# A change to a kernel

A Trainium2 kernel in Tile. Each change is traced through the code before it is run; then its result is given, and at the end why.

## The inputs

From the reference program:

~~~python
kernel_name = 'mk_cond_resid_d1_seqx_r2_324d77'
_drawn_inputs = setup_inputs
def setup_inputs(seed: int=0):
    np.random.seed(seed)
    _w = jnp.asarray
    def _rec_inputs():
        import jax
        import jax.numpy as jnp
        _rk = jax.random.key(seed)
        x = 7.22e-05 + 1 * jax.random.normal(jax.random.fold_in(_rk, 1), (16, 512, 1024), jnp.float32)
        _lenS = 512 - jax.random.randint(jax.random.fold_in(_rk, 7), (16,), 0, max(1, 512 // 4) + 1, jnp.int32)
        _lenS2 = 512 - jax.random.randint(jax.random.fold_in(_rk, 8), (16,), 0, max(1, 512 // 4) + 1, jnp.int32)
        cond_2048 = jax.random.bernoulli(jax.random.fold_in(_rk, 11), 0.5063, (16, 1024)).astype(jnp.float32)
        return (x, cond_2048)
    x, cond_2048 = _rec_inputs()
    def _L0_cond_setup():
        import jax, jax.numpy as jnp
        import numpy as np
        NH = 8
        NEG = -1e+30
        key = jax.random.key(seed)
        k1, k2, k3, k4 = jax.random.split(key, 4)
        B, D, T = (4, 512, 1024)
        x = jax.random.normal(k1, (B, D, T), dtype=jnp.float32)
        mask = jax.random.randint(k2, (B, T), 0, 2).astype(jnp.float32)
        lim = float(np.sqrt(6.0 / (D + D)))
        Wq = jax.random.uniform(k3, (D, D), dtype=jnp.float32, minval=-lim, maxval=lim)
        Wo = jax.random.uniform(k4, (D, D), dtype=jnp.float32, minval=-lim, maxval=lim)
        return {'x': x, 'mask': mask, 'Wq': Wq, 'Wo': Wo}
    _L0_cond_all = _L0_cond_setup()
    _L0_cond_in = {k: v for k, v in _L0_cond_all.items() if k in ('Wq', 'Wo')}
    del _L0_cond_all
    return {'x': x, 'cond_2048': cond_2048, 'L0_cond_Wq': _L0_cond_in['Wq'], 'L0_cond_Wo': _L0_cond_in['Wo']}
def setup_inputs(seed=0):
    import zlib
    import numpy as np
    out = dict(_drawn_inputs(seed))
    spreads = {}
    factors = {}
    for name, (base, spread) in spreads.items():
        noise = np.random.default_rng([zlib.crc32(name.encode()), seed]).standard_normal(out[name].shape)
        drawn = base * np.exp(spread * noise) if base else spread * noise
        out[name] = jnp.asarray(drawn.astype(out[name].dtype))
    for name, factor in factors.items():
        out[name] = (out[name] * factor).astype(out[name].dtype)
    return out
~~~

## The kernel

This version passes the check below. Parts that the changes do not touch are left out, as marked.

~~~python
from contextlib import ExitStack
import numpy as np
import concourse.bacc as bacc
import concourse.bass as bass
import concourse.tile as tile
from concourse import mybir
from concourse.bass_utils import run_bass_kernel_spmd
from concourse.masks import make_identity
F32 = mybir.dt.float32
F32R = mybir.dt.float32r
F16 = mybir.dt.float16
I32 = mybir.dt.int32
AF = mybir.ActivationFunctionType
ALU = mybir.AluOpType
AX = mybir.AxisListType
PS = bass.MemoryType.PSUM
P = 128
D = 512
T = 1024
H = 8
DK = 64
NP = H // 2
DC = D // P
TB = T // P
SCALE = 0.125
NEG = -1.0e30
C = 544
CT = C - 512
CH = C // 2
# ... lines 30 to 35 stand in the diff
    def __init__(self, ctx, tc, x, x_nat, mask_t, wq_t, wo_t, out):
        self.tc, self.nc = tc, tc.nc
        self.x, self.x_nat, self.out = x, x_nat, out
        self.B = x.shape[0] // T
# ... lines 40 to 168 stand in the diff
            nc.gpsimd.memset(t[:, :, CM + 1:].bitcast(F32), 0.0)
        self.vt = []
        for k in range(2):
# ... lines 172 to 203 stand in the diff
            s["ms"] = self.sb([P, DC], F32, "ms", 2)
        t = self.sb([P, T], F32, "xm", 2)
        nc.sync.dma_start(out=t, in_=self.x_nat[b, c * P:(c + 1) * P, :])
        nc.scalar.activation(t, t, AF.Copy, scale=1.0 / T, accum_out=s["ms"][:, c:c + 1])
    def xsplit(self, dst, src):
        nc = self.nc
        nc.vector.tensor_copy(self.xh[dst], src)
        nc.vector.tensor_tensor(self.xl[dst], src, self.xh[dst].bitcast(F32), ALU.subtract)
    def xt(self, b, c):
        nc, s = self.nc, self.st[b]
        if c < DC:
            pt = self.pm([P, 4, P])
            for k in range(4):
                nc.tensor.transpose(pt[:, k, :], s["xa"][k][:, c * P:(c + 1) * P], self.ident)
            self.xsplit((slice(None), c, slice(0, 512)), pt.rearrange("p k t -> p (k t)"))
        else:
            pt = self.pm([P, DC, CT])
            for k in range(DC):
                nc.tensor.transpose(pt[:, k, :], s["xt"][:CT, k * P:(k + 1) * P], self.ident[:CT, :CT])
            self.xsplit((slice(None), slice(None), slice(512, C)), pt)
            self.xsplit((slice(None), slice(None), CM), s["ms"])
    def query(self, b, e, g):
# ... lines 226 to 228 left out
        cols = slice(0, CH) if g == 0 else slice(CH, CQ)
# ... lines 230 to 232 left out
        for c in range(DC):
            for w, xx in ((wh, self.xh), (wh, self.xl), (wl, self.xh)):
                nc.tensor.matmul(pq, lhsT=w[:, c, e * P:(e + 1) * P], rhs=xx[:, c, cols],
                                 start=(k == 0), stop=(k == 3 * DC - 1))
                k += 1
        nc.scalar.copy(s["q"][:, e, cols], pq)
    def qsplit(self, b, e):
        nc, s = self.nc, self.st[b]
        q = s["q"][:, e, :C]
        nc.vector.tensor_tensor(q[:, NMIN:], q[:, NMIN:], s["hr"], ALU.mult)
        hl = self.sb([P, 2, C], F16, "hl", 1)
        nc.vector.tensor_copy(hl[:, 0, :], q)
        nc.vector.tensor_tensor(hl[:, 1, :], q, hl[:, 0, :], ALU.subtract)
        xx = self.sb([P, 4, C], F16, "xx", 5)
        lo, up = slice(0, DK), slice(DK, P)
        nc.sync.dma_start(out=xx[lo, 0:2, :], in_=hl[lo, :, :])
        nc.sync.dma_start(out=xx[up, 0, :], in_=hl[lo, 1, :])
        nc.sync.dma_start(out=xx[up, 1, :], in_=hl[lo, 0, :])
        nc.sync.dma_start(out=xx[lo, 2:4, :], in_=hl[up, :, :])
        nc.sync.dma_start(out=xx[up, 2, :], in_=hl[up, 1, :])
        nc.sync.dma_start(out=xx[up, 3, :], in_=hl[up, 0, :])
# ... lines 254 to 317 stand in the diff
            s["z"] = self.sb([P, H, 4], F32, "z", 2)
            s["zt"] = self.sb([P, 2], F32, "zt", 2)
        if i is None:
            pt = self.ps_s.tile([P, 2, 512], F32, tag="s", name="pss")
            for a in range(2):
                for g in range(2):
                    for r in range(HG):
                        xx, k = s["xx"][2 * p + r // 2], r % 2
                        nc.tensor.matmul(pt[r * CT:(r + 1) * CT, g, :CH], lhsT=xx[:, 2 * k, 512:C],
# ... lines 327 to 333 stand in the diff
        xx = s["xx"][p]
        for k in range(2):
            h = 2 * p + k
            pt = self.ps_s.tile([P, 2, 512], F32, tag="s", name="pss")
            for a in range(2):
                for g in range(2):
                    nc.tensor.matmul(pt[:, g, :CH], lhsT=xx[:, 2 * k, i * P:(i + 1) * P],
# ... lines 341 to 347 stand in the diff
        nc, s = self.nc, self.st[b]
        if i == 0:
            s["pav"] = self.ps_av.tile([P, 2, 512], F32, tag="av", name="pav")
        for g in range(2):
            for k in range(2):
                if i < 4:
                    v, e = s["v"][p][:, i, k * DK:(k + 1) * DK], ps[k]
                else:
                    v, e = s["vt"][:, 2 * p + k, :], s["pt"][p // 2]
# ... lines 357 to 445 stand in the diff
        S = [(p, i) for p in range(NP) for i in range(4)]
# ... lines 447 to 477 stand in the diff
            done, pos = 0.0, 0
            for st, (p, i) in enumerate(S):
                for f in free.get(st, []):
                    f()
                ps = self.scores(b, p, i)
                for f in todo:
                    f()
                goal = total * (st + 1) / N
                while pos < len(misc) and (done + misc[pos][0] / 2 <= goal or st == N - 1):
                    misc[pos][1]()
                    done += misc[pos][0]
                    pos += 1
                todo = []
                if i is not None:
                    todo = [L(self.attend, b, p, i, ps)]
                if (i == 3 and p % 2) or i is None:
# ... lines 494 to 501 stand in the diff
def general_batch(tc, pools, consts, b, x, mask, out):
    nc = tc.nc
    big, wrk, small, ps_s, ps_t, ps_o = pools
    ident, wq, wo = consts
    bs = bass.ds(b, 1)
    xt = big.tile([P, TB, D], F32, name="g_xt")
    nc.sync.dma_start(out=xt, in_=x[bs].rearrange("o (j p) d -> p (o j) d", p=P))
    cm = big.tile([P, T], F32, name="g_cm")
    nc.scalar.dma_start(out=cm, in_=mask[bs].broadcast_to([P, T]))
    rm = small.tile([P, TB], F32, name="g_rm")
    with nc.allow_non_contiguous_dma(reason="mask by token"):
        nc.scalar.dma_start(out=rm, in_=mask[bs].rearrange("o (j p) -> p (o j)", p=P))
    neg = big.tile([P, T], F32, name="g_neg")
    nc.vector.tensor_scalar(neg, cm, -1.0, -NEG, ALU.add, ALU.mult)
    xT = big.tile([P, DC, T], F32, name="g_xT")
    for c in range(DC):
        for g in range(2):
            pt = ps_t.tile([P, 4, P], F32, name="g_pt")
            for k in range(4):
                nc.tensor.transpose(pt[:, k, :], xt[:, 4 * g + k, c * P:(c + 1) * P], ident)
            nc.vector.tensor_copy(xT[:, c, g * 512:(g + 1) * 512], pt.rearrange("p k t -> p (k t)"))
    qT = big.tile([P, DC, T], F32, name="g_qT")
# ... lines 524 to 531 left out
    for j in range(TB):
        pt = ps_t.tile([P, 4, P], F32, name="g_pt")
# ... lines 534 to 536 left out
    for i in range(TB):
        ctx = wrk.tile([P, D], F32, name="g_ctx")
        for h in range(H):
# ... lines 540 to 558 left out
            for g in range(2):
                pt = ps_t.tile([P, 4, P], F32, name="g_pt")
# ... lines 561 to 569 left out
        pt = ps_t.tile([P, 4, P], F32, name="g_pt")
# ... lines 571 to 573 left out
        po = ps_o.tile([P, 512], F32, name="g_po")
# ... lines 575 to 578 left out
        nc.sync.dma_start(out=out[bs, i * P:(i + 1) * P, :].rearrange("o p d -> (o p) d"), in_=ot)
def general(tc, x, mask, wq_t, wo_t, out, B):
    nc = tc.nc
    xb = x.rearrange("(b t) d -> b t d", t=T)
    ob = out.rearrange("(b t) d -> b t d", t=T)
    with ExitStack() as c:
        pool = lambda name, bufs, **k: c.enter_context(tc.tile_pool(name=name, bufs=bufs, **k))
        k = pool("g_k", 1)
        pools = (pool("g_big", 1), pool("g_wrk", 2), pool("g_small", 4),
                 pool("g_pss", 1, space=PS), pool("g_pst", 2, space=PS), pool("g_pso", 2, space=PS))
        ident = k.tile([P, P], F32, name="g_ident")
        make_identity(nc, ident)
        wq = k.tile([P, DC, D], F32, name="g_wq")
        nc.sync.dma_start(out=wq, in_=wq_t.rearrange("(c p) e -> p c e", p=P))
        wo = k.tile([P, DC, D], F32, name="g_wo")
        nc.scalar.dma_start(out=wo, in_=wo_t.rearrange("(c p) e -> p c e", p=P))
        with tc.For_i(0, B, 1) as b:
            general_batch(tc, pools, (ident, wq, wo), b, xb, mask, ob)
def attention_kernel(tc, x, x_nat, mask_t, mask, wq_t, wo_t, out):
    nc = tc.nc
    B = x.shape[0] // T
# ... lines 600 to 608 stand in the diff
    return {
        "x_in": np.ascontiguousarray(np.transpose(x, (0, 2, 1))).reshape(B * T, D),
        "x_nat_in": np.ascontiguousarray(x),
        "mask_t_in": np.ascontiguousarray(np.transpose(cond_2048.reshape(B, TB, P), (2, 0, 1))),
        "mask_in": np.ascontiguousarray(cond_2048),
        "wq_in": np.ascontiguousarray(np.transpose(L0_cond_Wq)),
        "wo_in": np.ascontiguousarray(np.transpose(L0_cond_Wo)),
    }
def kernel(x, cond_2048, L0_cond_Wq, L0_cond_Wo):
    nc = bacc.Bacc("TRN2", target_bir_lowering=False, num_devices=1)
    arrays = arrays_of(x, cond_2048, L0_cond_Wq, L0_cond_Wo)
    aps = [nc.dram_tensor(n, a.shape, mybir.dt.from_np(a.dtype), kind="ExternalInput").ap() for n, a in arrays.items()]
    out = nc.dram_tensor("y_out", arrays["x_in"].shape, F32, kind="ExternalOutput").ap()
# ... lines 622 to 624 left out
    B, d, t = x.shape
    return np.ascontiguousarray(np.transpose(r.results[0]["y_out"].reshape(B, t, d), (0, 2, 1)))
~~~

## The check

Each version is built for the chip and then run in the instruction-level simulator with its race detector on. The run must end, and the outputs must be finite and agree with the reference within bounds. A version can fail by a data race, a semaphore race, a deadlock, NaN or inf, wrong values, a read of memory that it has not written, or a refusal by the build. The simulator fills memory that was never written with NaN and refuses most reads of bytes that still belong to an earlier tile. Tile gives a tile its slot at its first write; tiles of one tag take their slots in the order in which the code first writes them, while other ready work may be reordered; a deadlock over slots is found when the kernel is built.

## Change 1, to the kernel above

~~~diff
--- before.py
+++ after.py
@@ -30,6 +30,8 @@
 CQ = C + 2
 CM = C
 HG = H // 2
+CR = C + CT
+NB = TB + 1
 NMIN = 384
 MMAX = 60.0
 class Fast:
@@ -40,129 +42,60 @@
         pool = lambda name, bufs, **k: ctx.enter_context(tc.tile_pool(name=name, bufs=bufs, **k))
         self.const = pool("const", 1)
         self.one = pool("one", 1)
+        self.dram = pool("dram", 8, space=bass.MemoryType.DRAM)
         self.ps_s = pool("ps_s", 2, space=PS)
         self.ps_av = pool("ps_av", 1, space=PS)
         self.ps_m = pool("ps_m", 2, space=PS)
         self.st = {}
-        self.setup(mask_t, wq_t, wo_t)
+        self.scatters = []
+        self.w = {}
+        self.src = {"q": wq_t, "o": wo_t}
+        self.setup(mask_t)
     def sb(self, shape, dt, tag, bufs=1):
         return self.one.tile(shape, dt, tag=tag, bufs=bufs, name=tag)
     def pm(self, shape):
         return self.ps_m.tile(shape, F32, tag="m", name="pm")
-    def setup(self, mask_t, wq_t, wo_t):
+    def setup(self, mask_t):
         nc, const = self.nc, self.const
         B = self.B
-        NC = B * TB
-        fixed = lambda name, shape, dt=F32: const.tile(shape, dt, name=name)
-        mt = fixed("mt", [P, B, TB])
-        nc.sync.dma_start(out=mt, in_=mask_t)
-        self.ident = fixed("ident", [P, P])
-        make_identity(nc, self.ident)
-        self.ones8 = fixed("ones8", [H, P])
-        nc.vector.memset(self.ones8, 1.0)
-        tri = fixed("tri", [P, P], F16)
-        nc.vector.memset(tri, 1.0)
-        nc.gpsimd.affine_select(out=tri, in_=tri, pattern=[[1, P]], compare_op=ALU.is_gt, fill=0.0,
+        fixed = self.fixed = lambda name, shape, dt=F32: const.tile(shape, dt, name=name)
+        self.mt = fixed("mt", [P, B, TB])
+        nc.sync.dma_start(out=self.mt, in_=mask_t)
+        self.tri = fixed("tri", [P, P], F16)
+        nc.vector.memset(self.tri, 1.0)
+        nc.gpsimd.affine_select(out=self.tri, in_=self.tri, pattern=[[1, P]], compare_op=ALU.is_gt, fill=0.0,
                                 base=0, channel_multiplier=-1)
-        on16 = fixed("on16", [P, P], F16)
-        nc.vector.memset(on16, 1.0)
+        self.on16 = fixed("on16", [P, P], F16)
+        nc.vector.memset(self.on16, 1.0)
         def iota(name, shape, pattern, base=0, mult=0, dt=F32):
             t = fixed(name, shape, dt)
             nc.gpsimd.iota(t, pattern=pattern, base=base, channel_multiplier=mult,
                            allow_small_or_imprecise_dtypes=True)
             return t
-        tok = iota("tok", [P, TB], [[P, TB]], 0, 1)
-        kk = iota("kk", [P, TB - 1], [[P, TB - 1]], P, 0)
-        io8 = iota("io8", [P, TB], [[1, TB]], 0, 0)
+        self.tok = iota("tok", [P, TB], [[P, TB]], 0, 1)
+        self.kk = iota("kk", [P, NB - 1], [[P, NB - 1]], P, 0)
+        self.ionb = iota("ionb", [P, NB], [[1, NB]], 0, 0)
         self.io128 = iota("io128", [P, P], [[1, P]], 0, 0, F16)
-        slot4 = iota("slot4", [P, 4], [[P, 4]], 0, 1)
+        self.ident = fixed("ident", [P, P])
+        make_identity(nc, self.ident)
+        self.slot4 = iota("slot4", [P, 4], [[P, 4]], 0, 1)
         self.row = iota("row", [P, C - NMIN], [[1, C - NMIN]], NMIN, 0)
-        self.id4 = fixed("id4", [P, CT])
-        nc.vector.tensor_tensor(self.id4, self.ident[:, 0:CT], self.ident[:, CT:2 * CT], ALU.add)
-        nc.vector.tensor_tensor(self.id4, self.id4, self.ident[:, 2 * CT:3 * CT], ALU.add)
-        nc.vector.tensor_tensor(self.id4, self.id4, self.ident[:, 3 * CT:], ALU.add)
-        quad = fixed("quad", [P, HG])
-        nc.vector.tensor_reduce(quad, self.ident.rearrange("p (r t) -> p r t", r=HG), AX.X, ALU.add)
-        self.qsel = fixed("qsel", [P, HG, DK])
-        nc.vector.tensor_copy(self.qsel, quad.unsqueeze(2).broadcast_to([P, HG, DK]))
-        self.hsel = fixed("hsel", [H, HG, CT])
-        h4 = fixed("h4", [H, HG])
-        nc.vector.tensor_tensor(h4, self.ident[:H, 0:HG], self.ident[:H, HG:H], ALU.add)
-        nc.vector.tensor_copy(self.hsel, h4.unsqueeze(2).broadcast_to([H, HG, CT]))
-        self.dsel = fixed("dsel", [H, H + 2])
-        nc.vector.tensor_copy(self.dsel[:, :H], self.ident[:H, :H])
-        nc.vector.tensor_reduce(self.dsel[:, H:], self.ident[:H, :H].rearrange("h (g r) -> h g r", g=2), AX.X, ALU.add)
-        mb = self.sb([P, B, TB], F32, "v", 6)
-        nc.vector.tensor_scalar(mb, mt, 0.5, None, ALU.is_gt)
-        mh = self.sb([P, B, TB], F16, "v", 6)
-        nc.vector.tensor_copy(mh, mb)
-        pr = self.pm([P, B, TB])
-        nc.tensor.matmul(pr, lhsT=tri, rhs=mh, start=True, stop=False)
-        for s in range(1, TB):
-            nc.tensor.matmul(pr[:, :, s:], lhsT=on16, rhs=mh[:, :, :TB - s], start=False, stop=(s == TB - 1))
-        pn = self.pm([P, B])
-        for j in range(TB):
-            nc.tensor.matmul(pn, lhsT=on16, rhs=mh[:, :, j], start=(j == 0), stop=(j == TB - 1))
         self.n = fixed("n", [P, B])
-        nc.vector.tensor_copy(self.n, pn)
-        base = self.sb([P, B, TB], F32, "v", 6)
-        nc.vector.tensor_tensor(base, tok.unsqueeze(1).broadcast_to([P, B, TB]), pr, ALU.subtract)
-        nc.vector.tensor_tensor(base, base, self.n.unsqueeze(2).broadcast_to([P, B, TB]), ALU.add)
-        slot = self.sb([P, B, TB], F32, "v", 6)
-        nc.vector.tensor_tensor(slot, pr, base, ALU.subtract)
-        nc.vector.tensor_tensor(slot, slot, mb, ALU.mult)
-        nc.vector.tensor_tensor(slot, slot, base, ALU.add)
-        slf = slot.rearrange("p b j -> p (b j)")
-        ge = self.sb([P, NC, TB - 1], F32, "q")
-        nc.vector.tensor_tensor(ge, slf.unsqueeze(2).broadcast_to([P, NC, TB - 1]),
-                                kk.unsqueeze(1).broadcast_to([P, NC, TB - 1]), ALU.is_ge)
-        hi = self.sb([P, NC], F32, "v", 6)
-        nc.vector.tensor_reduce(hi, ge, AX.X, ALU.add)
-        self.lo = fixed("lo", [P, NC], F16)
-        nc.vector.scalar_tensor_tensor(self.lo, hi, -float(P), slf, ALU.mult, ALU.add)
-        oh = self.sb([P, NC, TB], F32, "xm", 2)
-        nc.vector.tensor_tensor(oh, hi.unsqueeze(2).broadcast_to([P, NC, TB]),
-                                io8.unsqueeze(1).broadcast_to([P, NC, TB]), ALU.is_equal)
-        self.oht = fixed("oht", [P, B, TB, TB], F16)
-        tj = tok.unsqueeze(2).broadcast_to([P, TB, TB])
-        for b in range(B):
-            nc.vector.tensor_tensor(self.oht[:, b], oh[:, b * TB:(b + 1) * TB, :], tj, ALU.mult)
+        self.lo = fixed("lo", [P, B, TB], F16)
+        self.oht = fixed("oht", [P, B, TB, NB], F16)
         self.hit = fixed("hit", [P, B, 4])
-        nc.vector.tensor_tensor(self.hit, slot4.unsqueeze(1).broadcast_to([P, B, 4]),
-                                self.n.unsqueeze(2).broadcast_to([P, B, 4]), ALU.is_lt)
-        tslot = fixed("tslot", [P, 1])
-        junk = self.sb([P, CT], F32, "v", 6)
-        nc.vector.tensor_tensor(junk, self.id4, self.row[:, 512 - NMIN:], ALU.mult)
-        nc.vector.tensor_reduce(tslot, junk, AX.X, ALU.add)
         self.hit_t = fixed("hit_t", [P, B])
-        nc.vector.tensor_scalar(self.hit_t, self.n, tslot, None, ALU.is_gt)
         self.npad = fixed("npad", [P, B])
-        nc.vector.tensor_scalar(self.npad, self.n, -1.0, float(C), ALU.mult, ALU.add)
         self.ok = fixed("ok", [P, B])
-        t1 = fixed("t1", [P, B])
-        nc.vector.tensor_scalar(self.ok, self.n, float(NMIN), None, ALU.is_ge)
-        nc.vector.tensor_scalar(t1, self.n, float(C), None, ALU.is_le)
-        nc.vector.tensor_tensor(self.ok, self.ok, t1, ALU.mult)
-        eq = self.sb([P, B, TB], F32, "v", 6)
-        nc.vector.tensor_tensor(eq, mt, mb, ALU.is_equal)
-        eqs = fixed("eqs", [P, B])
-        nc.vector.tensor_reduce(eqs, eq, AX.X, ALU.add)
-        eqh = fixed("eqh", [P, B], F16)
-        nc.vector.tensor_copy(eqh, eqs)
-        pe = self.pm([P, B])
-        nc.tensor.matmul(pe, lhsT=on16, rhs=eqh, start=True, stop=True)
-        nc.vector.tensor_scalar(t1, pe, float(T), None, ALU.is_equal)
-        nc.vector.tensor_tensor(self.ok, self.ok, t1, ALU.mult)
-        self.w = {}
-        for name, src in (("q", wq_t), ("o", wo_t)):
-            hi = fixed("w" + name + "h", [P, DC, D], F32R)
-            lo = fixed("w" + name + "l", [P, DC, D], F32R)
-            for c in range(DC):
-                raw = self.sb([P, D], F32, "xa", 13)
-                nc.scalar.dma_start(out=raw, in_=src[c * P:(c + 1) * P, :])
-                nc.vector.tensor_copy(hi[:, c, :], raw)
-                nc.vector.tensor_tensor(lo[:, c, :], raw, hi[:, c, :].bitcast(F32), ALU.subtract)
-            self.w[name] = hi, lo
+    def setup2(self):
+        nc, fixed = self.nc, self.fixed
+        self.ones4 = fixed("ones4", [HG, P])
+        nc.vector.memset(self.ones4, 1.0)
+        self.hsel = fixed("hsel", [HG, HG, CT])
+        nc.vector.tensor_copy(self.hsel, self.ident[:HG, :HG].unsqueeze(2).broadcast_to([HG, HG, CT]))
+        self.dsel = fixed("dsel", [HG, HG + 1])
+        nc.vector.tensor_copy(self.dsel[:, :HG], self.ident[:HG, :HG])
+        nc.vector.memset(self.dsel[:, HG:], 1.0)
         self.xh = fixed("xh", [P, DC, CQ], F32R)
         self.xl = fixed("xl", [P, DC, CQ], F32R)
         for t in (self.xh, self.xl):
@@ -172,32 +105,119 @@
             t = fixed(f"vt{k}", [P, H, DK])
             nc.gpsimd.memset(t, 0.0)
             self.vt.append(t)
+        self.tslot = fixed("tslot", [P, 1])
+        t = self.sb([P, P], F32, "v", 6)
+        nc.vector.tensor_tensor(t.rearrange("p (r t) -> p r t", r=HG), self.ident.rearrange("p (r t) -> p r t", r=HG),
+                                self.row[:, 512 - NMIN:].unsqueeze(1).broadcast_to([P, HG, CT]), ALU.mult)
+        nc.vector.tensor_reduce(self.tslot, t, AX.X, ALU.add)
+    def weights(self, name, src):
+        nc = self.nc
+        hi = self.fixed("w" + name + "h", [P, DC, D], F32R)
+        lo = self.fixed("w" + name + "l", [P, DC, D], F32R)
+        for c in range(DC):
+            raw = self.sb([P, D], F32, "xa", 13)
+            nc.scalar.dma_start(out=raw, in_=src[c * P:(c + 1) * P, :])
+            nc.vector.tensor_copy(hi[:, c, :], raw)
+            nc.vector.tensor_tensor(lo[:, c, :], raw, hi[:, c, :].bitcast(F32), ALU.subtract)
+        self.w[name] = hi, lo
+    def slots(self, b0, b1):
+        nc = self.nc
+        B = b1 - b0
+        NC = B * TB
+        bs = slice(b0, b1)
+        n = self.n[:, bs]
+        mb = self.sb([P, B, TB], F32, "v", 6)
+        nc.vector.tensor_scalar(mb, self.mt[:, bs], 0.5, None, ALU.is_gt)
+        mh = self.sb([P, B, TB], F16, "v", 6)
+        nc.vector.tensor_copy(mh, mb)
+        pr = self.pm([P, B, TB])
+        nc.tensor.matmul(pr, lhsT=self.tri, rhs=mh, start=True, stop=False)
+        for s in range(1, TB):
+            nc.tensor.matmul(pr[:, :, s:], lhsT=self.on16, rhs=mh[:, :, :TB - s], start=False, stop=(s == TB - 1))
+        pn = self.pm([P, B])
+        for j in range(TB):
+            nc.tensor.matmul(pn, lhsT=self.on16, rhs=mh[:, :, j], start=(j == 0), stop=(j == TB - 1))
+        nc.vector.tensor_copy(n, pn)
+        base = self.sb([P, B, TB], F32, "v", 6)
+        nc.vector.tensor_tensor(base, self.tok.unsqueeze(1).broadcast_to([P, B, TB]), pr, ALU.subtract)
+        nc.vector.tensor_tensor(base, base, n.unsqueeze(2).broadcast_to([P, B, TB]), ALU.add)
+        slot = self.sb([P, NC], F32, "v", 6)
+        s3 = slot.rearrange("p (b j) -> p b j", j=TB)
+        nc.vector.tensor_tensor(s3, pr, base, ALU.subtract)
+        nc.vector.tensor_tensor(s3, s3, mb, ALU.mult)
+        nc.vector.tensor_tensor(s3, s3, base, ALU.add)
+        far = self.sb([P, NC], F32, "v", 6)
+        nc.vector.tensor_scalar(far, slot, float(CR), float(640 - CR), ALU.is_ge, ALU.mult)
+        nc.vector.tensor_tensor(slot, slot, far, ALU.add)
+        ge = self.sb([P, NC, NB - 1], F32, "q")
+        nc.vector.tensor_tensor(ge, slot.unsqueeze(2).broadcast_to([P, NC, NB - 1]),
+                                self.kk.unsqueeze(1).broadcast_to([P, NC, NB - 1]), ALU.is_ge)
+        hi = self.sb([P, NC], F32, "v", 6)
+        nc.vector.tensor_reduce(hi, ge, AX.X, ALU.add)
+        nc.vector.scalar_tensor_tensor(self.lo[:, bs].rearrange("p b j -> p (b j)"), hi, -float(P), slot, ALU.mult, ALU.add)
+        oh = self.sb([P, NC, NB], F32, "q")
+        nc.vector.tensor_tensor(oh, hi.unsqueeze(2).broadcast_to([P, NC, NB]),
+                                self.ionb.unsqueeze(1).broadcast_to([P, NC, NB]), ALU.is_equal)
+        for b in range(B):
+            nc.vector.tensor_tensor(self.oht[:, b0 + b], oh[:, b * TB:(b + 1) * TB, :],
+                                    self.tok.unsqueeze(2).broadcast_to([P, TB, NB]), ALU.mult)
+    def facts(self, b0, b1):
+        nc = self.nc
+        B = b1 - b0
+        bs = slice(b0, b1)
+        n, ok = self.n[:, bs], self.ok[:, bs]
+        nc.vector.tensor_tensor(self.hit[:, bs], self.slot4.unsqueeze(1).broadcast_to([P, B, 4]),
+                                n.unsqueeze(2).broadcast_to([P, B, 4]), ALU.is_lt)
+        nc.vector.tensor_scalar(self.hit_t[:, bs], n, self.tslot, None, ALU.is_gt)
+        nc.vector.tensor_scalar(self.npad[:, bs], n, -1.0, float(C), ALU.mult, ALU.add)
+        t = self.sb([P, B], F32, "v", 6)
+        nc.vector.tensor_scalar(ok, n, float(NMIN), None, ALU.is_ge)
+        nc.vector.tensor_scalar(t, n, float(C), None, ALU.is_le)
+        nc.vector.tensor_tensor(ok, ok, t, ALU.mult)
+        mb = self.sb([P, B, TB], F32, "v", 6)
+        nc.vector.tensor_scalar(mb, self.mt[:, bs], 0.5, None, ALU.is_gt)
+        nc.vector.tensor_tensor(mb, self.mt[:, bs], mb, ALU.is_equal)
+        e = self.sb([P, B], F32, "v", 6)
+        nc.vector.tensor_reduce(e, mb, AX.X, ALU.add)
+        eh = self.sb([P, B], F16, "v", 6)
+        nc.vector.tensor_copy(eh, e)
+        pe = self.pm([P, B])
+        nc.tensor.matmul(pe, lhsT=self.on16, rhs=eh, start=True, stop=True)
+        nc.vector.tensor_scalar(t, pe, float(T), None, ALU.is_equal)
+        nc.vector.tensor_tensor(ok, ok, t, ALU.mult)
     def index(self, b):
         nc = self.nc
-        s = self.st[b] = {"xa": [], "xx": [], "v": [], "c": []}
+        s = self.st[b] = {"xa": [], "xx": [], "v": [], "c": [], "nm": [], "corr": [], "rd": []}
         ol = self.sb([P, TB, P], F16, "tmp", 2)
-        lo = self.lo[:, b * TB:(b + 1) * TB]
+        lo = self.lo[:, b]
         nc.vector.tensor_tensor(ol, self.io128.unsqueeze(1).broadcast_to([P, TB, P]),
                                 lo.unsqueeze(2).broadcast_to([P, TB, P]), ALU.is_equal)
-        pi = self.pm([P, TB])
+        pi = self.pm([P, NB])
         for j in range(TB):
             nc.tensor.matmul(pi, lhsT=ol[:, j, :], rhs=self.oht[:, b, j, :], start=(j == 0), stop=(j == TB - 1))
-        s["idx"] = self.sb([P, TB], I32, "idx", 4)
+        s["idx"] = self.sb([P, NB], I32, "idx", 6)
         nc.vector.tensor_scalar(s["idx"], pi, float(b * T), None, ALU.add)
+        if b % 2:
+            o = self.st[b - 1]
+            s["two"] = o["two"] = self.sb([P, 2], I32, "two", 3)
+            for k, i in enumerate((o["idx"], s["idx"])):
+                nc.vector.tensor_copy(s["two"][k * 64:(k + 1) * 64, 0:1], i[:64, 4:5])
+                nc.vector.tensor_copy(s["two"][k * 64:(k + 1) * 64, 1:2], i[:64, 8:9])
         s["hr"] = self.sb([P, C - NMIN], F32, "hr", 2)
         nc.vector.tensor_scalar(s["hr"], self.row, self.n[:, b:b + 1], None, ALU.is_lt)
         s["nh"] = self.sb([P, C - NMIN], F32, "nh", 3)
         nc.vector.tensor_scalar(s["nh"], self.row, self.n[:, b:b + 1], None, ALU.is_ge)
-    def rows(self, b, j, tile, n=P):
-        s = self.st[b]
+    def rows(self, idx, tile):
+        n = idx.shape[0]
         self.nc.gpsimd.indirect_dma_start(out=tile[:n], out_offset=None, in_=self.x,
-                                          in_offset=bass.IndirectOffsetOnAxis(ap=s["idx"][:n, j:j + 1], axis=0))
+                                          in_offset=bass.IndirectOffsetOnAxis(ap=idx, axis=0))
         return tile
     def gather(self, b, j):
+        s = self.st[b]
         if j < 4:
-            self.st[b]["xa"].append(self.rows(b, j, self.sb([P, D], F32, "xa", 13)))
+            s["xa"].append(self.rows(s["idx"][:, j:j + 1], self.sb([P, D], F32, "xa", 13)))
         else:
-            self.st[b]["xt"] = self.rows(b, 4, self.sb([P, D], F32, "xt", 1), CT)
+            s["xt"] = self.rows(s["idx"][:CT, 4:5], self.sb([P, D], F32, "xt"))
     def mean(self, b, c):
         nc, s = self.nc, self.st[b]
         if c == 0:
@@ -254,64 +274,75 @@
         s["xx"].append(xx)
     def squares(self, v, dst):
         nc = self.nc
-        sq = self.sb([P, H, DK], F32, "tmp", 2)
+        sq = self.sb([P, H, DK], F32, "tmp", 2)[:, :v.shape[1]]
         nc.vector.tensor_tensor(sq, v, v, ALU.mult)
         nc.vector.tensor_reduce(dst, sq, AX.X, ALU.add)
     def value(self, b, e):
         nc, s = self.nc, self.st[b]
         if e == 0:
-            s["sd"] = self.sb([P, DC + 1, H], F32, "sd")
+            s["sd"] = self.sb([P, DC, H], F32, "sd")
         pv = self.pm([P, 4, P])
-        if e < DC:
-            for k in range(4):
-                nc.tensor.transpose(pv[:, k, :], s["q"][:, e, k * P:(k + 1) * P], self.ident)
-            v = self.sb([P, 4, P], F32, "v", 6)
-            nc.scalar.copy(v, pv)
-            s["v"].append(v)
-            self.squares(v.rearrange("p k (h d) -> p (k h) d", h=2), s["sd"][:, e, :])
-        else:
+        for k in range(4):
+            nc.tensor.transpose(pv[:, k, :], s["q"][:, e, k * P:(k + 1) * P], self.ident)
+        v = self.sb([P, 4, P], F32, "v", 6)
+        nc.scalar.copy(v, pv)
+        s["v"].append(v)
+        self.squares(v.rearrange("p k (h d) -> p (k h) d", h=2), s["sd"][:, e, :])
+    def value_tail(self, b, g):
+        nc, s = self.nc, self.st[b]
+        if g == 0:
             s["vt"] = self.vt[b % 2]
-            for k in range(DC):
-                nc.tensor.transpose(pv[:CT, k, :], s["q"][:, k, 512:C], self.ident)
-            for h in range(H):
-                r = h % HG * CT
-                src, dst = pv[:CT, h // 2, h % 2 * DK:h % 2 * DK + DK], s["vt"][r:r + CT, h, :]
-                nc.vector.tensor_copy(dst, src) if h % 2 else nc.scalar.copy(dst, src)
-            self.squares(s["vt"], s["sd"][:, DC, :])
-            s["mq"] = self.sb([P, DC], F32, "mq", 3)
-            nc.vector.tensor_copy(s["mq"], s["q"][:, :, CM])
-    def shift(self, b):
-        nc, s = self.nc, self.st[b]
-        sm = self.sb([P, H], F32, "sm", 2)
+            s["sdt"] = self.sb([P, H], F32, "sdt")
+        hs = slice(HG * g, HG * g + HG)
+        pv = self.pm([P, 2, P])
+        for k in range(2):
+            nc.tensor.transpose(pv[:CT, k, :], s["q"][:, 2 * g + k, 512:C], self.ident)
+        for r in range(HG):
+            src, dst = pv[:CT, r // 2, r % 2 * DK:r % 2 * DK + DK], s["vt"][r * CT:(r + 1) * CT, HG * g + r, :]
+            nc.vector.tensor_copy(dst, src) if r % 2 else nc.scalar.copy(dst, src)
+        self.squares(s["vt"][:, hs, :], s["sdt"][:, hs])
+    def shift(self, b, g):
+        nc, s = self.nc, self.st[b]
+        hs = slice(HG * g, HG * g + HG)
+        sm = self.sb([P, HG], F32, "sm", 2)
         nc.vector.tensor_reduce(sm.rearrange("p (e h) -> p e h", h=2),
-                                s["sd"][:, :DC, :].rearrange("p e (k h) -> p e h k", h=2), AX.X, ALU.max)
-        nc.vector.tensor_tensor(sm, sm, s["sd"][:, DC, :], ALU.max)
-        pt = self.pm([H, P])
+                                s["sd"][:, 2 * g:2 * g + 2, :].rearrange("p e (k h) -> p e h k", h=2), AX.X, ALU.max)
+        nc.vector.tensor_tensor(sm, sm, s["sdt"][:, hs], ALU.max)
+        pt = self.pm([HG, P])
         nc.tensor.transpose(pt, sm, self.ident)
-        m8 = self.sb([H, 1], F32, "m8", 2)
-        nc.vector.tensor_reduce(m8, pt, AX.X, ALU.max)
-        dg = self.sb([H, H + 2], F32, "dg", 2)
-        nc.vector.tensor_scalar(dg, self.dsel, m8, -SCALE, ALU.mult, ALU.mult)
-        pb = self.pm([P, H + 2])
-        nc.tensor.matmul(pb[:, :H], lhsT=self.ones8, rhs=dg[:, :H], start=True, stop=True)
-        nc.tensor.matmul(pb[:, H:], lhsT=self.hsel.rearrange("h r t -> h (r t)"), rhs=dg[:, H:], start=True, stop=True)
-        s["nm"] = self.sb([P, H + 2], F32, "nm", 2)
-        nc.vector.tensor_copy(s["nm"], pb)
-        okm = self.sb([P, H], F32, "okm")
-        nc.vector.tensor_scalar(okm, s["nm"][:, :H], -MMAX, None, ALU.is_ge)
+        m = self.sb([HG, 1], F32, "m", 2)
+        nc.vector.tensor_reduce(m, pt, AX.X, ALU.max)
+        dg = self.sb([HG, HG + 1], F32, "dg", 2)
+        nc.vector.tensor_scalar(dg, self.dsel, m, -SCALE, ALU.mult, ALU.mult)
+        pb = self.pm([P, HG + 1])
+        nc.tensor.matmul(pb[:, :HG], lhsT=self.ones4, rhs=dg[:, :HG], start=True, stop=True)
+        nc.tensor.matmul(pb[:, HG:], lhsT=self.hsel.rearrange("h r t -> h (r t)"), rhs=dg[:, HG:], start=True, stop=True)
+        nm = self.sb([P, HG + 1], F32, "nm", 4)
+        nc.vector.tensor_copy(nm, pb)
+        okm = self.sb([P, HG], F32, "okm")
+        nc.vector.tensor_scalar(okm, nm[:, :HG], -MMAX, None, ALU.is_ge)
         ok1 = self.sb([P, 1], F32, "ok1")
         nc.vector.tensor_reduce(ok1, okm, AX.X, ALU.min)
         nc.vector.tensor_tensor(self.ok[:, b:b + 1], self.ok[:, b:b + 1], ok1, ALU.mult)
-        s["corr"] = self.sb([P, H + 2], F32, "corr", 3)
-        nc.scalar.activation(s["corr"], s["nm"], AF.Exp)
-        nc.vector.tensor_scalar(s["corr"], s["corr"], self.npad[:, b:b + 1], None, ALU.mult)
+        corr = self.sb([P, HG + 1], F32, "corr", 6)
+        nc.scalar.activation(corr, nm, AF.Exp)
+        nc.vector.tensor_scalar(corr, corr, self.npad[:, b:b + 1], None, ALU.mult)
+        s["nm"].append(nm)
+        s["corr"].append(corr)
+    def means(self, b):
+        nc, s = self.nc, self.st[b]
+        s["mq"] = self.sb([P, DC], F32, "mq", 3)
+        nc.vector.tensor_copy(s["mq"], s["q"][:, :, CM])
     def before(self, b):
         L = lambda f, *a: lambda: f(b, *a)
         u = [(0, L(self.mean, c)) for c in range(DC)]
-        u += [(0.45, L(self.xt, c)) for c in range(DC)] + [(0.2, L(self.xt, DC))]
-        for e in range(DC):
-            u += [(1.37, L(self.query, e, 0)), (1.37, L(self.query, e, 1)), (0, L(self.qsplit, e)), (0.45, L(self.value, e))]
-        return u + [(0.45, L(self.value, DC)), (0.3, L(self.shift))]
+        u += [(0.45, L(self.xt, c)) for c in range(DC)] + [(0.25, L(self.xt, DC))]
+        w = []
+        for g in range(2):
+            for e in (2 * g, 2 * g + 1):
+                w += [(1.37, L(self.query, e, 0)), (1.37, L(self.query, e, 1)), (0, L(self.qsplit, e)), (0.45, L(self.value, e))]
+            w += [(0.25, L(self.value_tail, g)), (0.2, L(self.shift, g))]
+        return u + w[:len(w) // 2], w[len(w) // 2:] + [(0, L(self.means))]
     def scores(self, b, p, i):
         nc, s = self.nc, self.st[b]
         if "z" not in s:
@@ -327,7 +358,7 @@
                                          rhs=xx[:, 2 * k + a, g * CH:(g + 1) * CH], start=(a == 0), stop=(a == 1))
             t = self.sb([P, C], F32, "pt", 2)
             nc.scalar.activation(t.rearrange("p (g c) -> p g c", g=2), pt[:, :, :CH], AF.Exp,
-                                 bias=s["nm"][:, H + p:H + p + 1], scale=SCALE, accum_out=s["zt"][:, p:p + 1])
+                                 bias=s["nm"][p][:, HG:], scale=SCALE, accum_out=s["zt"][:, p:p + 1])
             s["pt"] = s.get("pt", []) + [t]
             return None
         res = []
@@ -341,7 +372,7 @@
                                      rhs=xx[:, 2 * k + a, g * CH:(g + 1) * CH], start=(a == 0), stop=(a == 1))
             t = self.sb([P, C], F32, "p", 4)
             nc.scalar.activation(t.rearrange("p (g c) -> p g c", g=2), pt[:, :, :CH], AF.Exp,
-                                 bias=s["nm"][:, h:h + 1], scale=SCALE, accum_out=s["z"][:, h, i:i + 1])
+                                 bias=s["nm"][p // 2][:, h % HG:h % HG + 1], scale=SCALE, accum_out=s["z"][:, h, i:i + 1])
             res.append(t)
         return res
     def attend(self, b, p, i, ps):
@@ -357,89 +388,112 @@
                 nc.tensor.matmul(s["pav"][k * DK:(k + 1) * DK, g, :CH], lhsT=v, rhs=e[:, g * CH:(g + 1) * CH],
                                  start=(i == 0), stop=(i == 4))
         if i == 4:
-            c = self.sb([P, C], F32, "c", 4)
+            c = self.sb([P, C], F32, "c", 3)
             nc.scalar.copy(c.rearrange("p (g c) -> p g c", g=2), s["pav"][:, :, :CH])
             s["c"].append(c)
     def recip(self, b, p):
         nc, s = self.nc, self.st[b]
-        hs = slice(2 * p, 2 * p + 2)
-        r = self.sb([P, 2, 4], F32, "r", 2)
-        nc.vector.tensor_tensor(r, s["z"][:, hs, :], s["corr"][:, hs].unsqueeze(2).broadcast_to([P, 2, 4]), ALU.subtract)
-        nc.vector.tensor_scalar(r, r, 1e-35, None, ALU.max)
-        nc.vector.reciprocal(r, r)
-        nc.vector.tensor_tensor(r, r, self.hit[:, b, :].unsqueeze(1).broadcast_to([P, 2, 4]), ALU.mult)
-        s["rx"] = self.sb([P, 4, 2, DK], F32, "rx", 2)
-        nc.vector.tensor_copy(s["rx"], r.rearrange("p h k -> p k h").unsqueeze(3).broadcast_to([P, 4, 2, DK]))
+        hs, g = slice(2 * p, 2 * p + 2), p // 2
+        corr = s["corr"][g]
+        r = self.sb([P, 9], F32, "r", 2)
+        m = r[:, :8].rearrange("p (h k) -> p h k", k=4)
+        k = 9 if p % 2 == 0 else 8
+        nc.vector.tensor_tensor(m, s["z"][:, hs, :], corr[:, p % 2 * 2:p % 2 * 2 + 2].unsqueeze(2).broadcast_to([P, 2, 4]), ALU.subtract)
+        if k == 9:
+            nc.vector.tensor_tensor(r[:, 8:], s["zt"][:, g:g + 1], corr[:, HG:], ALU.subtract)
+        nc.vector.tensor_scalar(r[:, :k], r[:, :k], 1e-35, None, ALU.max)
+        nc.vector.reciprocal(r[:, :k], r[:, :k])
+        nc.vector.tensor_tensor(m, m, self.hit[:, b, :].unsqueeze(1).broadcast_to([P, 2, 4]), ALU.mult)
+        if k == 9:
+            nc.vector.tensor_tensor(r[:, 8:], r[:, 8:], self.hit_t[:, b:b + 1], ALU.mult)
+        pt = self.pm([9, P])
+        nc.tensor.transpose(pt[:k], r[:, :k], self.ident)
+        rr = self.sb([9, P], F32, "rr", 2)
+        nc.vector.tensor_copy(rr[:k], pt[:k])
+        rd = self.dram.tile([9, P], F32, tag="rd", name="rd")
+        s["rd"].append(rd)
+        nc.sync.dma_start(out=rd[:k], in_=rr[:k])
+        rb = self.sb([P, C], F32, "rb", 2)
+        for k in range(2):
+            half = slice(k * DK, (k + 1) * DK)
+            nc.sync.dma_start(out=rb[half, :512],
+                              in_=rd[4 * k:4 * k + 4, :].rearrange("k t -> (k t)").unsqueeze(0).broadcast_to([DK, 512]))
+            t = (2 * p + k) % HG * CT
+            nc.sync.dma_start(out=rb[half, 512:], in_=s["rd"][2 * g][8:9, t:t + CT].broadcast_to([DK, CT]))
+        s.setdefault("rb", {})[p] = rb
     def norm(self, b, p):
         nc, s = self.nc, self.st[b]
+        o = b % 2 * 64
         if p == 0:
             s["ch"] = self.sb([P, NP, 512], F32R, "ch")
             s["cl"] = self.sb([P, NP, 512], F32R, "cl")
-        pt = self.pm([P, 4, P])
-        for i in range(4):
-            nc.tensor.transpose(pt[:, i, :], s["rx"][:, i, :, :].rearrange("p h d -> p (h d)"), self.ident)
-        c = s["c"][p][:, :512]
-        nc.vector.tensor_tensor(c, c, pt.rearrange("p k t -> p (k t)"), ALU.mult)
-        nc.vector.scalar_tensor_tensor(c[:, NMIN:], s["nh"][:, :512 - NMIN], s["mq"][:, p:p + 1], c[:, NMIN:], ALU.mult, ALU.add)
-        nc.vector.tensor_copy(s["ch"][:, p, :], c)
-        nc.vector.tensor_tensor(s["cl"][:, p, :], c, s["ch"][:, p, :].bitcast(F32), ALU.subtract)
-    def recip_tail(self, b):
-        nc, s = self.nc, self.st[b]
-        r = self.sb([P, 2], F32, "rt", 2)
-        nc.vector.tensor_tensor(r, s["zt"], s["corr"][:, H:], ALU.subtract)
-        nc.vector.tensor_scalar(r, r, 1e-35, None, ALU.max)
-        nc.vector.reciprocal(r, r)
-        nc.vector.tensor_scalar(r, r, self.hit_t[:, b:b + 1], None, ALU.mult)
-        s["rxt"] = self.sb([P, 2, HG, DK], F32, "rxt")
-        for g in range(2):
-            nc.vector.tensor_scalar(s["rxt"][:, g], self.qsel, r[:, g:g + 1], None, ALU.mult)
-    def norm_tail(self, b):
-        nc, s = self.nc, self.st[b]
-        pt = self.pm([P, NP, CT])
-        for p in range(NP):
-            nc.tensor.matmul(pt[:, p, :], lhsT=s["rxt"][:, p // 2, p % 2 * 2:p % 2 * 2 + 2, :].rearrange("p h d -> p (h d)"),
-                             rhs=self.id4, start=True, stop=True)
-        c4 = self.sb([P, NP, P], F32, "tmp", 2)
-        nc.vector.tensor_copy(c4[:, :, CT:], s["mq"].unsqueeze(2).broadcast_to([P, NP, P - CT]))
-        for p in range(NP):
-            nc.vector.tensor_tensor(c4[:, p, :CT], s["c"][p][:, 512:], pt[:, p, :], ALU.mult)
-        fix = self.sb([P, NP, CT], F32, "fix")
-        nc.vector.tensor_tensor(fix, s["nh"][:, 512 - NMIN:].unsqueeze(1).broadcast_to([P, NP, CT]),
-                                s["mq"].unsqueeze(2).broadcast_to([P, NP, CT]), ALU.mult)
-        nc.vector.tensor_tensor(c4[:, :, :CT], c4[:, :, :CT], fix, ALU.add)
-        s["cth"] = self.sb([P, NP, P], F32R, "cth")
-        s["ctl"] = self.sb([P, NP, P], F32R, "ctl")
-        nc.vector.tensor_copy(s["cth"], c4)
-        nc.vector.tensor_tensor(s["ctl"], c4, s["cth"].bitcast(F32), ALU.subtract)
-    def late(self, b, j):
-        self.st[b].setdefault("xi", {})[j] = self.rows(b, j, self.sb([P, D], F32, "xi", 4))
-    def project(self, b, i):
-        nc, s = self.nc, self.st[b]
+            if b % 2 == 0:
+                s["ct"] = self.sb([P, NP, P], F32R, "cth"), self.sb([P, NP, P], F32R, "ctl")
+            else:
+                s["ct"] = self.st[b - 1]["ct"]
+            th, tl = s["ct"]
+            mean = s["mq"].unsqueeze(2).broadcast_to([P, NP, CT])
+            nc.vector.tensor_copy(th[:, :, o + CT:o + 64], mean)
+            nc.vector.tensor_tensor(tl[:, :, o + CT:o + 64], mean, th[:, :, o + CT:o + 64].bitcast(F32), ALU.subtract)
+        th, tl = (t[:, p, o:o + CT] for t in s["ct"])
+        c = s["c"][p]
+        nc.vector.tensor_tensor(c, c, s["rb"][p], ALU.mult)
+        nc.vector.scalar_tensor_tensor(c[:, NMIN:], s["nh"], s["mq"][:, p:p + 1], c[:, NMIN:], ALU.mult, ALU.add)
+        ch, cl = s["ch"][:, p, :], s["cl"][:, p, :]
+        nc.vector.tensor_copy(ch, c[:, :512])
+        nc.vector.tensor_tensor(cl, c[:, :512], ch.bitcast(F32), ALU.subtract)
+        nc.vector.tensor_copy(th, c[:, 512:])
+        nc.vector.tensor_tensor(tl, c[:, 512:], th.bitcast(F32), ALU.subtract)
+    def product(self, ch, cl, cols):
+        nc = self.nc
         po = self.pm([P, D])
         wh, wl = self.w["o"]
-        ch, cl = (s["ch"], s["cl"]) if i < 4 else (s["cth"], s["ctl"])
-        cols = slice(i * P, (i + 1) * P) if i < 4 else slice(0, P)
         k = 0
         for e in range(DC):
             for a, w in ((ch, wh), (cl, wh), (ch, wl)):
                 nc.tensor.matmul(po, lhsT=a[:, e, cols], rhs=w[:, e, :], start=(k == 0), stop=(k == 3 * DC - 1))
                 k += 1
-        if i == 4:
-            s["ub"] = self.sb([P, D], F32, "ub")
-            nc.scalar.copy(s["ub"][0:64], po[64:128])
-            nc.scalar.copy(s["ub"][64:128], po[64:128])
-        x = s["xa"][i] if i < 4 else s["xi"][4]
+        return po
+    def project(self, b, i):
+        s = self.st[b]
+        po = self.product(s["ch"], s["cl"], slice(i * P, (i + 1) * P))
+        x = s["xa"][i]
+        self.nc.vector.tensor_tensor(x, po, x, ALU.add)
+        self.scatter(s["idx"][:, i:i + 1], x)
+    def late(self, b, j):
+        s = self.st[b]
+        idx = s["two"][:, (j - 4) // 4:(j - 4) // 4 + 1] if j in (4, 8) else s["idx"][:, j:j + 1]
+        s.setdefault("xi", {})[j] = self.rows(idx, self.sb([P, D], F32, "xi", 4)), idx
+    def project_tail(self, b):
+        nc, s = self.nc, self.st[b]
+        po = self.product(*s["ct"], slice(0, P))
+        us = self.sb([P, D], F32, "tmp", 2)
+        nc.scalar.copy(us, po)
+        x, idx = s["xi"][4]
         nc.vector.tensor_tensor(x, po, x, ALU.add)
-        self.scatter(b, i, x)
-    def rest(self, b, j):
-        s = self.st[b]
-        x = s["xi"][j]
-        self.nc.vector.tensor_tensor(x, x, s["ub"], ALU.add)
-        self.scatter(b, j, x)
-    def scatter(self, b, j, x):
-        idx = self.st[b]["idx"][:, j:j + 1]
-        self.nc.gpsimd.indirect_dma_start(out=self.out, out_offset=bass.IndirectOffsetOnAxis(ap=idx, axis=0),
-                                          in_=x, in_offset=None)
+        self.scatter(idx, x)
+        ud = self.dram.tile([2, D], F32, tag="ud", name="ud")
+        for k in range(2):
+            nc.sync.dma_start(out=ud[k:k + 1, :], in_=us[k * 64 + CT:k * 64 + CT + 1, :])
+        s["ub"] = []
+        for k in range(3):
+            ub = self.sb([P, D], F32, "ub", 3)
+            if k < 2:
+                nc.sync.dma_start(out=ub, in_=ud[k:k + 1, :].broadcast_to([P, D]))
+            else:
+                for h in range(2):
+                    nc.sync.dma_start(out=ub[h * 64:(h + 1) * 64], in_=ud[h:h + 1, :].broadcast_to([64, D]))
+            s["ub"].append(ub)
+    def rest(self, b, j, k):
+        x, idx = self.st[b]["xi"][j]
+        self.nc.vector.tensor_tensor(x, x, self.st[b | 1]["ub"][k], ALU.add)
+        self.scatter(idx, x)
+    def scatter(self, idx, x):
+        i = self.nc.gpsimd.indirect_dma_start(out=self.out, out_offset=bass.IndirectOffsetOnAxis(ap=idx, axis=0),
+                                              in_=x, in_offset=None).ins
+        self.tc.declare_no_dep(i, group="scatter", reason="the slots of all batches are different rows")
+        self.tc.add_to_no_dep_group("scatter", i)
+        self.scatters.append(i)
     def run(self, flag):
         B = self.B
         L = lambda f, *a: lambda: f(*a)
@@ -447,31 +501,50 @@
         S.insert(4, (0, None))
         S.insert(13, (1, None))
         N = len(S)
-        for b in range(min(B, 2)):
-            self.index(b)
-            for j in range(5):
-                self.gather(b, j)
-        for _, f in self.before(0):
+        self.slots(0, 1)
+        self.index(0)
+        for j in range(5):
+            self.gather(0, j)
+        self.weights("q", self.src["q"])
+        self.setup2()
+        self.facts(0, 1)
+        first, second = self.before(0)
+        for _, f in first:
             f()
+        begin = second + [(0.3, L(self.slots, 1, B)), (0.1, L(self.facts, 1, B)), (0.3, L(self.index, 1))]
+        begin += [(0, L(self.gather, 1, j)) for j in range(5)] + [(0, L(self.weights, "o", self.src["o"]))]
         todo = []
         for b in range(B + 1):
             pre, post, free = [], [], {}
+            o = b - 1
             if b >= 1:
-                o = b - 1
-                post = [(0, L(self.recip, o, 3)), (0, L(self.recip_tail, o)), (0.45, L(self.norm, o, 3)), (0.5, L(self.norm_tail, o)),
-                        (2.6, L(self.project, o, 4))] + [(0, L(self.rest, o, j)) for j in range(5, TB)]
-                post += [(2.6, L(self.project, o, i)) for i in range(4)]
-                free[0] = [L(self.late, o, j) for j in range(4, TB)]
+                post = [(0.1, L(self.recip, o, 3))]
+                if o % 2:
+                    free[0] = [L(self.late, o, 4)] + [L(self.late, o - 1, j) for j in range(5, 8)]
+            tail = []
+            if b >= 2 and o % 2:
+                tail = [(2.6, L(self.project_tail, o))]
+                tail += [(0, L(self.rest, o - 1, j, 0)) for j in range(5, 8)]
+            if b >= 3 and o % 2 == 0:
+                free[0] = [L(self.late, o - 1, j) for j in range(5, 9)]
+                post += [(0, L(self.rest, o - 1, j, 1)) for j in range(5, 8)] + [(0, L(self.rest, o - 1, 8, 2))]
+            if b >= 1:
+                post += [(0, L(self.norm, o, 3))] + tail + [(2.6, L(self.project, o, i)) for i in range(4)]
+            if b == B:
+                post += [(0, L(self.late, o, j)) for j in range(5, 9)]
+                post += [(0, L(self.rest, o, j, 1)) for j in range(5, 8)] + [(0, L(self.rest, o, 8, 2))]
             if b + 1 < B:
-                pre = self.before(b + 1)
+                pre = sum(self.before(b + 1), [])
                 if b:
                     for j in range(5):
-                        free.setdefault(1 + j, []).append(L(self.gather, b + 1, j))
+                        free.setdefault(j // 2, []).append(L(self.gather, b + 1, j))
             if b + 2 < B:
                 pre = pre[:-4] + [(0.5, L(self.index, b + 2))] + pre[-4:]
             misc = post[:-2] + pre + post[-2:] if pre else post
+            if b == 0:
+                misc = begin + misc
             if b == B:
-                for f in todo + free[0] + [f for _, f in misc]:
+                for f in todo + free.get(0, []) + [f for _, f in misc]:
                     f()
                 break
             total = sum(c for c, _ in misc)
@@ -494,8 +567,9 @@
                     q = p if i == 3 else 2 * p
                     todo.append(L(self.attend, b, q, 4, None))
                     if q < 3:
-                        todo += [L(self.recip, b, q), L(self.norm, b, q)]
-            self.st.pop(b - 2, None)
+                        todo.append(L(self.recip, b, q))
+                        free.setdefault(st + 3, []).append(L(self.norm, b, q))
+            self.st.pop(b - 4, None)
         bad = self.const.tile([1, 1], F32, name="bad")
         self.nc.vector.tensor_reduce(bad, self.ok[0:1, :], AX.X, ALU.add)
         self.nc.vector.tensor_scalar(flag, bad, -1.0, float(B), ALU.mult, ALU.add)
@@ -600,9 +674,14 @@
     with tc.tile_pool(name="flag", bufs=1) as fp:
         flag = fp.tile([1, 1], I32, name="flag")
         with ExitStack() as ctx:
-            Fast(ctx, tc, x, x_nat, mask_t, wq_t, wo_t, out).run(flag)
+            fast = Fast(ctx, tc, x, x_nat, mask_t, wq_t, wo_t, out)
+            fast.run(flag)
         bad = nc.values_load(flag, min_val=0, max_val=B)
         with tc.If(bad > 0):
+            first = nc.vector.memset(flag, 0)
+            for i in fast.scatters:
+                tc.add_manual_dep(first.ins, i.name, mybir.DependencyInfo(mybir.DependencyClass.Sync, mybir.DependencyReason.DATA),
+                                  reason="the rows are written again")
             general(tc, x, mask, wq_t, wo_t, out, B)
 def arrays_of(x, cond_2048, L0_cond_Wq, L0_cond_Wo):
     B = x.shape[0]
~~~

### Trace

1. Hunks in order.
   - Constants `CR`=576, `NB`=9.
   - `setup` keeps masks, iotas, the identity and result tiles. `setup2`, `weights`, `slots` and `facts` take the rest. They use tags `v` (6), `q` (1), `xa` (13) and PSUM `m` (2).
   - `index` makes nine columns and a pair tile `two` (3); `idx` has 6 buffers.
   - `value_tail`, `shift` and `nm`/`corr` become per head group g; `means` is split off.
   - `c` goes from 4 to 3. `recip` now goes PSUM, `rr`, DRAM `rd` (8), then `rb` (2). `norm` takes over the tail, with `cth`/`ctl` shared by two batches.
   - `project_tail` sends the mean rows through DRAM `ud` to `ub` (3). Scatters join a no-dep group.
   - `run` is rescheduled. The fallback waits on every scatter.

2. Slot numbering. `far` adds 640-576=64 to slots >= 576, so 576..1023 become 640..1087. `kk` holds 128..1024, so `hi` reaches 8 and `lo` stays 0..127. Column 4 is filled on partitions 0..63 (slots 512..575), columns 5..7 fully, column 8 on 0..63. `two` takes `i[:64, 4:5]` and `i[:64, 8:9]` of both batches, and `late` uses `two` for j=4 and 8. Per pair that is 8 xa blocks, 2×3 full blocks and two 128-row pair blocks: 2048 rows, each once. The zero indices in column 4, partitions 64..127, are read by neither gather (`[:CT]`) nor scatter.

3. Does tag `v` lock up when `slots(1, B)` runs inside batch 0? Batch 0 holds four `v`; `mb`, `base` and `slot` are live together, so a seventh is wanted. The cost total is about 23.7 over 18 steps, 1.32 a step, so `slots` is emitted about st 5 or 6. `slot` waits for `v[0]`, whose last reader is attend(0,0,3). That needs `p`, `ps_s` and `pav`, none produced by `slots`. Meanwhile `pr` keeps one `m` buffer and `pn` frees the other by `tensor_copy(n, pn)`. `facts` needs three at once (`t`, `mb`, `e`) and is freed the same way. No cycle.

4. Tag `q`, one buffer. `second` ends with `means`, the last reader of q(0). Then come `ge`, read by the reduce, and `oh`, read by the `oht` loop, and only later q(1). In order.

5. First reads against writes in batch 0. `first` holds w[:10], all of g=0: xx[0..1], v[0..1], nm[0], corr[0], vt heads 0..3. Step 4, `(0, None)`, reads `xx[0]`, `xx[1]`, `nm[0]`: present. `second` (6.83) finishes about st 5; scores p=2 start at st 9 and norm(0,0) reads `mq` at st 7. `facts(0,1)` runs after `setup2` writes `tslot` and before shift(0,0) multiplies `ok`. weights "o" precede the projects in batch 1.

6. Batch b≥1: gathers at st 0,0,1,1,2. Two projects cost 5.3 with recip, against 1.48 a step, so xt(b+1,0) comes at st 3, after all four `xa` exist. `xa` peaks at 12 of 13.

7. `ch` has one buffer, and norm(b,0) at st 7 writes it while project(b-1,2..3) sit at the end of misc. Can this close a cycle with `c`=3? c(b,0), c(b,1), c(b,2) can wait for `ch`. c(b,0) itself needs c(b-1,1), and c(b,2) needs c(b-1,3), both released by norms writing the older `ch`. c(b,3) needs norm(b,0), hence project(b-1,3), emitted earlier. That project's PSUM `m` comes after pre(b+1): xx(b+1,3) needs xx(b,2), read by scores p=2 and tail p=1, which need c(b,1) at most; v(b+1,3) needs v(b,1). `nm` holds two batches in 4, `corr` three in 6, `nh` and `mq` three in 3, with norm(b-1,3) at the head of misc. None of these waits on c(b,3). Acyclic.

8. r uses 9 columns for even p, 8 for odd, and no use goes past `[:k]`. `rd[4k:4k+4]` follows the (h k) order of `m`. Row 8 is read from `s["rd"][2 * g]`, written by the even p of that group with k=9. t=(2p+k)%4*32 agrees with the tail layout r*CT. So `rb` is written over all 544 columns in both halves. `rb`(b,2) waits only on the multiply in norm(b,0), not on `ch`. `rd` lasts through two recips at most. The DMA write then read of `rd` is a tracked tile dependency; the Trainium skill's DMA page asks for a completion wait between them, and the layer generates it from that dependency.

9. `cth`: the even batch writes columns 0..63 (32 contexts, 32 means), the odd one 64..127. project_tail(o odd) is emitted early in iteration o+1, before norm(o+1,0) at st 7 allocates the next. All 128 columns are written. `us` rows 32 and 96 are mean rows; `ub[0]`, `ub[1]` and the halves of `ub[2]` suit columns 5..7 of each batch and column 8 of the pair.

10. `xi`=4: iteration even b takes late(o,4) and o-1's 5..7; odd b takes 5..8 of the odd batch. Each set's rests are emitted before the next set. At b=16 the second set follows the first inside `post`. `st.pop(b - 4)` leaves b-2. `idx` spans b-2..b+2, five of six.

11. `shift`: `pb` has two start=True groups in one bank, disjoint columns, each a single matmul. The Trainium skill's PSUM page says `first_mm` clears bits, not data, so the first columns survive. `sdt[:, hs]` is written by value_tail(g) just before. `po` in project_tail is read by ScalarE and VectorE; these same-bank accesses are serialized within the tensor.

12. Scatters without mutual order: could two touch one row? Step 2 gives disjoint rows for real indices. Each still depends on its `x` add and on `idx`. Gathers read `self.x`, not `self.out`. The fallback's memset carries a Sync dependency from each scatter, and the fallback runs only if `bad` > 0. How the detector treats indirect rows, and the general path's left-out lines, are not decidable here.

13. Space: `rb` +4352, `ub` +4096, `rr` +1024, `oht` +256; against this `rx` -4096, `c` -2176, `rxt` -2048, `qsel` -1024, and `fix` and `id4` also go. Roughly neutral.

14. Nothing found fails on a printed line. The riskiest new access is the unordered scatter into `self.out`, closed by the permutation of step 2 and by `tc.declare_no_dep(i, group="scatter", ...)` covering scatters only. The slot waits of steps 3 and 7 come next and are acyclic. The forecast is a pass.

Verdict before the run: it passes the check (chance of passing: 70 in 100).

### Result

The version passed the check.

## Why change 1 passed

A near version was refused by the build:

~~~text
ValueError: Not enough space for pool "one" with 151.3125 kb per partition, max_allocated=0 in MemoryType.SB. There was 148.125 kb per partition left
  Pool allocated at kernel.py:42
  line 702, in kernel: attention_kernel(tc, *aps, out)
  line 674, in attention_kernel: with tc.tile_pool(name="flag", bufs=1) as fp:
~~~

From that version to this one:

~~~diff
--- before.py
+++ after.py
@@ -389,5 +389,5 @@
                                  start=(i == 0), stop=(i == 4))
         if i == 4:
-            c = self.sb([P, C], F32, "c", 4)
+            c = self.sb([P, C], F32, "c", 3)
             nc.scalar.copy(c.rearrange("p (g c) -> p g c", g=2), s["pav"][:, :, :CH])
             s["c"].append(c)
@@ -468,5 +468,5 @@
         nc, s = self.nc, self.st[b]
         po = self.product(*s["ct"], slice(0, P))
-        us = self.sb([P, D], F32, "us")
+        us = self.sb([P, D], F32, "tmp", 2)
         nc.scalar.copy(us, po)
         x, idx = s["xi"][4]
~~~

The place nearest to breaking is the SBUF budget. The near version asked for 151.3125 kb in pool "one" with 148.125 kb left, so it was 3.1875 kb over, and the build refused it.

Two lines differ. `c = self.sb([P, C], F32, "c", 3)` drops one buffer of 544 × 4 = 2176 bytes, or 2.125 kb. `us = self.sb([P, D], F32, "tmp", 2)` drops a tag `us` of 512 × 4 = 2048 bytes, or 2 kb. It adds nothing to `tmp`, whose `ol` and `sq` already take 2048 bytes. Together they save 4.125 kb, giving a derived 147.1875 kb, which leaves 0.9375 kb. Either saving alone would still be over (149.1875 or 149.3125 kb). The rule is the message's: the whole pool must fit what is left.

Three `c` buffers bring a slot question. `c(b,3)` takes the slot of `c(b,0)`, which `norm(b,0)` releases. That norm waits for `ch`, hence for `project(b-1,3)`, emitted before `c(b,3)` and not dependent on it. The build found no deadlock.

Scatters taken out of mutual ordering stay safe because `far` and `two` make their rows disjoint, and the fallback's `memset` depends on every scatter.

On a chip. No chip run of this version is shown, and a pass in the simulator leaves that open.

The trace in hindsight. Steps 7 and 12 carry the pass: the acyclic wait on three `c` buffers and the disjoint scatter rows. Step 13 lists correct differences, but "Roughly neutral" gives no absolute total, so whether the pool fits was a guess. From the near message this version has only 0.9375 kb to spare, the tightest margin in the change, and the trace did not reach it.

Step 2 is false in "The zero indices in column 4, partitions 64..127": `nc.vector.tensor_scalar(s["idx"], pi, float(b * T), None, ALU.add)` makes them b × 1024, zero only for batch 0. Its conclusion that they go unused holds. Step 6 gives 1.48 a step and st 3 for every b from 1, but they hold only for odd b: for even b, `project_tail` adds 2.6 ahead of the projects, so xt(b+1,0) comes at st 4 or later. Its conclusion that all four `xa` exist by then holds.

The result settles step 12's doubt about the detector and the indirect scatters in this run. It does not show whether the fallback ran, since no value of `bad` is printed.

To carry over. When a change trades SBUF buffers between tags, form the pool's total in bytes against what is left, and for each tag cut by one buffer follow which release the next first write now waits for.
